# A change to a kernel

A Trainium2 kernel in raw Bass. Each change is traced through the code before it is run; then its result is given, and at the end why.

## The inputs

From the reference program:

~~~python
kernel_name = 'mk_gnn_ffn_d1_gnn_r32_2986a3'
~~~

The reference program's inputs, by name, type and shape:

~~~text
x: float32 [10000, 768]
src: int32 [10000]
dst: int32 [10000]
L0_gnn_W1: float32 [768, 2048]
L0_gnn_a1_src: float32 [4, 512]
L0_gnn_a1_dst: float32 [4, 512]
L0_gnn_b1: float32 [2048]
L0_gnn_W2: float32 [2048, 768]
L0_gnn_a2_src: float32 [1, 768]
L0_gnn_a2_dst: float32 [1, 768]
L0_gnn_b2: float32 [768]
L0_ffn_w_fc: float32 [96, 768]
L0_ffn_b_fc: float32 [96]
L0_ffn_w_proj: float32 [768, 96]
L0_ffn_b_proj: float32 [768]
L0_ffn_alpha_e: float32 [3]
L0_ffn_alpha_r: float32 [3]
~~~

## The kernel

This version passes the check below. Parts that the changes do not touch are left out, as marked.

~~~python
from contextlib import ExitStack
import numpy as np
import concourse.bass as bass
from concourse import mybir
ALU = mybir.AluOpType
ACT = mybir.ActivationFunctionType
AX = mybir.AxisListType
F32 = mybir.dt.float32
F16 = mybir.dt.float16
I32 = mybir.dt.int32
N = 10000
E = 10000
D = 768
HEADS, HID = 4, 512
DH = HEADS * HID
F = 96
DC = D // 128
KC = DH // 128
EP, EC = 128, 79
FULL, TAIL = E // EC, E % EC
SN = 500
NS = N // SN
TN = 125
NT = SN // TN
WN = 50
NW = N // WN
# ... lines 27 to 33 stand in the diff
OE = 128
# ... lines 35 to 38 left out
        self.count, self.step = N // nodes, nodes // WN
LAYER1 = Plan(WN, WE, NW + 1)
LAYER2 = Plan(OT, OE, 2 * (NW + 1))
TABLE = LAYER2.chunks + LAYER2.count + 1
FAR = 1.0e6
LOW = -1.0e30
SX = 2.0 ** 11
SA = 2.0 ** 14
W2C = D + 4
W2 = D + 2
EPS = 1e-5
class Chain:
    def __init__(self, eng, sem, base=0):
        self.eng, self.sem, self.base, self.n = eng, sem, base, 0
    def put(self, ins):
        self.n += 1
        return ins.then_inc(self.sem, 1)
    def wait(self):
        self.eng.wait_ge(self.sem, self.base + self.n)
    def link(self, ins):
        self.put(ins)
        self.wait()
class Mem:
    def __init__(self, nc, ctx, tag):
        self.nc, self.ctx, self.tag, self.sems = nc, ctx, tag, []
        ctx.callback(self.free_semaphores)
    def free_semaphores(self):
        self.nc.clear_and_free_semaphores(self.sems)
        self.nc.all_engine_barrier()
    def sb(self, name, shape, dt=F32):
        return self.ctx.enter_context(self.nc.sbuf_tensor(f"{self.tag}_{name}", shape, dt))
    def ps(self, name, shape, dt=F32):
        return self.ctx.enter_context(self.nc.psum_tensor(f"{self.tag}_{name}", shape, dt))
    def sem(self, name):
        self.sems.append(self.nc.alloc_semaphore(f"{self.tag}_{name}"))
        return self.sems[-1]
def row_parts(rows):
    cut = rows // 16 * 16
    return [(0, cut), (cut, rows)] if rows % 16 else [(0, rows)]
def persistent(nc, ctx, c):
    c.ident = ctx.enter_context(nc.sbuf_tensor("ident", [128, 128], F32))
    c.ones = ctx.enter_context(nc.sbuf_tensor("ones", [128, 128], F32))
    c.table = ctx.enter_context(nc.sbuf_tensor("table", [1, TABLE], I32))
def layer_weights(nc, ctx, c):
    c.b1 = ctx.enter_context(nc.sbuf_tensor("b1c", [128, KC], F32))
    c.b1s = ctx.enter_context(nc.sbuf_tensor("b1s", [128, KC], F32))
    c.scale = ctx.enter_context(nc.sbuf_tensor("scale", [128, 16], F32))
    c.w1h, c.w1l = (ctx.enter_context(nc.sbuf_tensor(n, [128, DC, DH], F16)) for n in ("w1h", "w1l"))
    c.w2h, c.w2l = (ctx.enter_context(nc.sbuf_tensor(n, [128, KC, W2C], F16)) for n in ("w2h", "w2l"))
def stage_constants(nc, c):
    with ExitStack() as ctx:
# ... lines 90 to 93 left out
        def _(pool):
            nc.gpsimd.memset(c.ident[:], 0.0).then_inc(zeroed, 1)
            nc.gpsimd.memset(c.ones[:], 1.0).then_inc(done, 1)
            pool.wait_ge(zeroed, 1)
            nc.gpsimd.affine_select(out=c.ident[:], in_=c.ident[:], compare_op=ALU.not_equal, fill=1.0, base=0,
                                    pattern=[[-1, 128]], channel_multiplier=1).then_inc(done, 1)
# ... lines 100 to 137 stand in the diff
            with eng.Fori(1, NJ - 1) as j:
# ... lines 139 to 142 left out
        def within(s, lo=0, hi=NS):
            return lo <= s < hi if isinstance(s, int) else True
        @block.sync
        def _(sp):
            def hold(sem, value):
                sp.wait_ge(sem, value)
# ... lines 149 to 208 stand in the diff
                    q.put(nc.vector.bn_aggr(mv[:, b, t], stats[:, t].rearrange("p a b -> p (a b)")))
                q.wait()
                nc.vector.tensor_scalar(ve[:, b], mv[:, b, :, 1], EPS, None, ALU.add).then_inc(var_ready, 1)
            def refine(u, b):
                q = Chain(dve, chain, PER * u + 3 * NT)
                dve.wait_ge(pow_ready, u + 1)
# ... lines 215 to 250 stand in the diff
                dve.wait_ge(w1_in[k], 16)
                for side, a in ((0, asrc), (1, adst)):
                    for h in range(HEADS):
                        cols = slice(h * HID, h * HID + HID)
                        at = side * HEADS + h
                        if ch.n >= 2:
                            dve.wait_ge(v_chain, ch.n - 1)
# ... lines 258 to 329 stand in the diff
        self.nc, self.c, self.io, self.dst, self.loaded = nc, c, io, dst, loaded
        self.raw = m.sb("wraw", [128, KC * W2C])
# ... lines 332 to 338 left out
        self.edges, self.before = m.sb("edges", [EP, NW // 8, EC]), m.sb("before", [EP, NW])
# ... lines 340 to 343 left out
        self.pm, self.pb = m.ps("pm", [4, 128]), m.ps("pb", [128, 4])
        self.pw = m.ps("pw", [1, NW])
        self.b_in, self.w1_in, self.w2_in, self.a_in = (m.sem(n) for n in ("b_in", "w1_in", "w2_in", "a_in"))
# ... lines 347 to 350 left out
        self.scale_ready, self.hi, self.lo = m.sem("scale_ready"), m.sem("hi"), m.sem("lo")
# ... lines 352 to 367 left out
        step = n // self.PIECES
        hi, lo = (flat(c.w1h), flat(c.w1l)) if which == 0 else (flat(c.w2h), flat(c.w2l))
# ... lines 370 to 373 left out
        for which in range(2):
# ... lines 375 to 388 left out
        ch = Chain(dve, self.steps)
# ... lines 390 to 392 left out
        part = NW // 8
# ... lines 394 to 440 left out
        for i, hi, lo, raw in self.parts(0):
# ... lines 442 to 456 left out
        for i, hi, lo, raw in self.parts(1):
# ... lines 458 to 465 left out
LOWS = 128
HIGHS = -(-N // LOWS)
BF16 = mybir.dt.bfloat16
class Match:
    SIDES = (("src", 1, 4), ("dst", 2, 3))
    def __init__(self, nc, c, m, table, src, dst, gsrc, gdst):
        self.nc, self.c, self.table = nc, c, table
# ... lines 473 to 488 left out
        self.rows = [m.ps(f"rows{b}", [EP, 512]) for b in range(2)]
# ... lines 490 to 536 left out
        for i, (side, at, n) in enumerate(self.items):
# ... lines 538 to 570 left out
    def tensor(self, pe):
# ... lines 572 to 593 left out
        for i, (side, at, n) in enumerate(self.items):
            if i >= 2:
                pe.wait_ge(self.apart_ready, i - 1)
            for k in range(n):
                ins = pe.matmul(self.spread[i % 2][:, k], self.pick[:, at + k:at + k + 1].broadcast_to([EC, LOWS]),
# ... lines 599 to 603 left out
def stage_softmax(nc, c, io, table, rec, heads, extra=None, matched=False, tag="sm"):
    H = heads
    with ExitStack() as ctx:
# ... lines 607 to 613 stand in the diff
        raw, l, ls = (m.sb(n, [EP, H, EC]) for n in ("raw", "l", "ls"))
# ... lines 615 to 622 left out
        loaded, init = m.sem("loaded"), m.sem("init")
        got_src, got_dst = m.sem("got_src"), m.sem("got_dst")
        chain, edge_ready, turned, carry_ready, back = (m.sem(n) for n in ("chain", "edge_ready", "turned",
                                                                         "carry_ready", "back"))
        shifted, exps, record_ready, stored = (m.sem(n) for n in ("shifted", "exps", "record_ready", "stored"))
# ... lines 628 to 669 left out
        def _(dve):
# ... lines 671 to 742 left out
            nc.vector.memset(raw[:], 0.0).then_inc(shifted, 1)
            dve.wait_ge(exps, 2)
            scan(a, cont, ex, ALU.mult, ALU.add, 0.0, False)
            scan(b, pen_l, a, ALU.add, ALU.max, LOW, True)
# ... lines 747 to 752 stand in the diff
            for h in range(H):
                ch.put(nc.vector.tensor_tensor(record[:, :, 4 + h], exs[:, h], first[:], ALU.mult))
            ch.wait()
            nc.vector.memset(raw[:], 0.0).then_inc(record_ready, 1)
# ... lines 757 to 766 left out
        def _(pe):
# ... lines 768 to 771 left out
            for n in range(4):
                pe.wait_ge(edge_ready, n + 1)
                pe.transpose(pe_t[0:H, 0, 0:EP], edge[:, 0], c.ident[0:EP, 0:EP])
                pe.transpose(pe_t[0:H, 1, 0:EP], edge[:, 1], c.ident[0:EP, 0:EP]).then_inc(turned, 1)
# ... lines 776 to 783 stand in the diff
    return range(at, at + 2) if 0 <= at < WPS else range(0)
# ... lines 785 to 796 left out
def windows_with_extras(eng, c, plan, first, count, chunk, any_of_them=None):
# ... lines 798 to 809 left out
    for half in range(2):
        sp.dma_start(slots[XE * half:XE * half + XE, :], rec[bass.ds(start, XE), :]).then_inc(sem, 16)
def extra_slot_math(nc, ch, plan, slots, rel, far, off, idx, idx_ready, w, heads):
# ... lines 813 to 816 left out
    nc.vector.tensor_tensor(idx[nodes, :], slots[nodes, 9:10], far[nodes, :], ALU.add).then_inc(idx_ready, 1)
    ch.put(nc.vector.tensor_copy(w[edges, :], slots[edges, 0:heads]))
    ch.link(nc.vector.tensor_scalar(w[nodes, :], slots[nodes, 4:4 + heads], slots[nodes, 8:9], None, ALU.subtract))
def stage_layers(nc, c, io, dr):
    with ExitStack() as ctx:
# ... lines 822 to 828 stand in the diff
        is_edge, is_self = m.sb("is_edge", [128, 1]), m.sb("is_self", [128, 1])
# ... lines 830 to 834 left out
        near = m.sb("near", [128, 2, WN], F16)
# ... lines 836 to 842 stand in the diff
        xw, xwh, xwl = m.sb("xw", [128, HEADS]), m.sb("xwh", [128, HEADS], F16), m.sb("xwl", [128, HEADS], F16)
# ... lines 844 to 846 left out
        (init, posed, slots_in, idx_ready, mask_ready, looked, a_ready, z_done, zh_ready, zl_ready, p1_done, ex_ready,
         y_ready, g_ready, gh_ready, gl_ready, tile_done, h2a, h2b, chain, setup, held, paused,
         xslots_free, xslots_in, xidx_ready, xgathered, xa_ready, xz_done, xz_added, xchain) = (m.sem(n) for n in (
             "init", "posed", "slots_in", "idx_ready", "mask_ready", "looked", "a_ready", "z_done", "zh_ready", "zl_ready",
             "p1_done", "ex_ready", "y_ready", "g_ready", "gh_ready", "gl_ready", "tile_done", "h2a", "h2b", "chain",
# ... lines 852 to 858 stand in the diff
            return tile[:, 2 * k:2 * k + 2, :, WN * i:WN * i + WN].rearrange("p k h n -> p (k h) n")
        @block.sync
        def _(sp):
            def load_slots(q, first):
                if not first:
# ... lines 864 to 869 stand in the diff
                load_extra_slots(nc, sp, c, LAYER1, dr.rec1, xslots, xslots_in, w, k)
            def body(s, first, last):
# ... lines 872 to 874 left out
                sp.dma_start(dr.x1[strip, :], io["x"][strip, :]).then_inc(x_copied, 16)
                for t in range(NT):
                    sp.wait_ge(h2a, NT * s + t + 1)
# ... lines 878 to 886 stand in the diff
            sp.wait_ge(init, 3)
            load_slots(0, True)
            windows_with_extras(sp, c, LAYER1, 0, WPS, extra_chunk)
            body(0, True, False)
# ... lines 891 to 898 stand in the diff
            nc.gpsimd.iota(posi[:], pattern=[[1, 128]], base=-WE, channel_multiplier=0).then_inc(posed, 1)
            nc.gpsimd.iota(idx[:, 0:1], pattern=[[0, 1]], base=-WE, channel_multiplier=1).then_inc(posed, 1)
            def hold(sem, value):
                pool.wait_ge(sem, value)
                pool.sem_inc(held, 1)
            pool.wait_ge(posed, 2)
            def gather(q, first):
                hold(idx_ready, q + 1)
# ... lines 907 to 917 stand in the diff
            with pool.Fori(1, NS) as q:
                gather(q, False)
                windows_with_extras(pool, c, LAYER1, WPS * q, WPS, extra_chunk)
# ... lines 921 to 927 stand in the diff
# ... lines 928 to 936 left out
            for i in range(WPS):
# ... lines 938 to 940 left out
                for h in range(HEADS):
                    ch.put(nc.vector.tensor_copy(slots[:, i, h:h + 1], is_self[:]))
# ... lines 943 to 951 stand in the diff
                qc.put(nc.vector.tensor_tensor(rel[:], slots[:, :, 9], woff[:], ALU.add))
                qc.link(nc.vector.tensor_tensor(own[:], slots[:, :, 10], wself[:], ALU.add))
                qc.put(nc.vector.tensor_scalar(woff[:], woff[:], step_off[:, 0:1], None, ALU.add))
                qc.put(nc.vector.tensor_scalar(wself[:], wself[:], step_self[:, 0:1], None, ALU.add))
# ... lines 956 to 961 stand in the diff
                nc.vector.tensor_scalar(mask[:, i % 2], pos[:], rel[:, i:i + 1], None, ALU.is_equal).then_inc(mask_ready, 1)
            def weights(qc, q):
# ... lines 964 to 984 left out
            def extra_chunk(i, w, k):
                xc = Chain(dve, xchain, XPER * k)
                dve.wait_ge(xslots_in, 32 * k + 32)
                extra_slot_math(nc, xc, LAYER1, xslots, xrel, xfar, xoff[:, bass.ds(i, 1)], xidx, xidx_ready, xw, HEADS)
                xc.put(nc.vector.tensor_scalar(near[:, 0], pos[:, WE:], xrel[:, 0:1], None, ALU.is_equal))
# ... lines 990 to 996 stand in the diff
                nc.vector.tensor_tensor(al[:, 0], m_, of(xwl), ALU.mult).then_inc(xa_ready, 1)
                dve.wait_ge(xz_done, k + 1)
                for j in range(3):
# ... lines 1000 to 1002 left out
                    part, total = as_window(ex[:, 0]), as_window(y[:, 0])
# ... lines 1004 to 1016 left out
            def elu_low(s, k):
                dve.wait_ge(gh_ready, KC * s + k + 1)
                nc.vector.tensor_tensor(gl[:, k, 0:SN], y[:, k % 2], gh[:, k, 0:SN], ALU.subtract).then_inc(gl_ready, 1)
            def body(s, first, last):
# ... lines 1021 to 1026 stand in the diff
                        elu_low(s, k - 1)
# ... lines 1028 to 1031 left out
                    if k == ROWS_CHUNK + 1:
                        qc.wait()
                    for i in masks_beside(k):
# ... lines 1035 to 1058 stand in the diff
                assert last or qc.n == per, qc.n
            qc = Chain(dve, setup, ch.n)
            slot_math(qc, 0, True)
            qc.wait()
            for i in range(WPS):
                window_mask(0, i, True)
# ... lines 1065 to 1071 stand in the diff
            assert qc.n == per, qc.n
# ... lines 1073 to 1079 left out
        def _(act):
            def high_parts(q, i):
                for k in range(3):
# ... lines 1083 to 1088 stand in the diff
                    if not (first and k < 2):
# ... lines 1090 to 1093 left out
                    nc.scalar.activation(y[:, k % 2], p, ACT.Identity, bias=c.b1s[:, k:k + 1], scale=c.scale[:, 9:10])\
# ... lines 1095 to 1103 stand in the diff
                nc.scalar.activation(gh[:, k, 0:SN], y[:, k % 2], ACT.Copy).then_inc(gh_ready, 1)
# ... lines 1105 to 1111 stand in the diff
                body(s, False, False)
            body(NS - 1, False, True)
        @block.tensor
        def _(pe):
            pe.wait_ge(init, 2)
            def look_up(q, i):
                pe.wait_ge(mask_ready, WPS * q + i + 1)
# ... lines 1119 to 1131 stand in the diff
                        pe.wait_ge(zl_ready, 3 * (WPS * q + i - 1) + k + 1)
                    for d in (2 * k, 2 * k + 1):
# ... lines 1134 to 1140 stand in the diff
                ins.then_inc(xz_done, 1)
# ... lines 1142 to 1201 left out
        slots, rows, acc = m.sb("slots", [128, REC]), m.sb("rows", [128, D]), m.sb("acc", [OT, D])
        rel, far, idx, w_ = m.sb("rel", [128, 1]), m.sb("far", [128, 1]), m.sb("idx", [128, 1], I32), m.sb("w", [128, 1])
        offi, off = m.sb("offi", [128, NO], I32), m.sb("off", [128, NO])
        posi, pos, att = m.sb("posi", [128, 128], I32), m.sb("pos", [128, 128]), m.sb("att", [128, 128])
        pa, pb = m.ps("pa", [128, 512]), m.ps("pb", [128, D - 512])
# ... lines 1207 to 1269 left out
GT = 10
# ... lines 1271 to 1276 left out
ROWS_AT, LOOKS_AT, WEIGHTS_AT, REST_AT = 3, 4, 7, 9
# ... lines 1278 to 1295 left out
        xt = m.sb("xt", [128, 2, DC, OT])
        rows = m.sb("rows", [OE, GT, D])
        slots = m.sb("slots", [OE, GT, REC])
        rel, far, woff, rel_now, w_now = (m.sb(n, [OE, GT]) for n in ("rel", "far", "woff", "rel_now", "w_now"))
# ... lines 1300 to 1305 left out
        stats, mv = m.sb("stats", [OT, 2, 2, 6]), m.sb("mv", [OT, 2, 2])
        ve, nm, rough, sq, rstd, shift = (m.sb(n, [OT, 2]) for n in ("ve", "nm", "rough", "sq", "rstd", "shift"))
# ... lines 1308 to 1324 left out
        gathered = [m.sem(f"gathered{b}") for b in range(GT)]
# ... lines 1326 to 1396 left out
            def hold(sem, value):
                pool.wait_ge(sem, value)
                pool.sem_inc(held, 1)
# ... lines 1400 to 1647 left out
def build(nc, ins, out):
# ... lines 1649 to 1662 stand in the diff
            stage_layers(nc, c, io, dr)
        stage_softmax(nc, c, io, dr.logit2, dr.rec2, 1, matched=True, tag="sm2")
        stage_extra_rows(nc, c, io, dr)
        stage_output(nc, c, io, dr)
def kernel(**inputs):
# ... lines 1668 to 1670 left out
    arrays, ins = {}, {}
    for name, value in inputs.items():
        a = np.ascontiguousarray(value)
        arrays[f"in_{name}_dram"] = a
        ins[name] = nc.dram_tensor(f"in_{name}_dram", a.shape, mybir.dt.from_np(a.dtype), kind="ExternalInput").ap()
# ... lines 1676 to 1679 left out
~~~

## The check

Each version is built for the chip and then run in the instruction-level simulator with its race detector on. The run must end, and the outputs must be finite and agree with the reference within bounds. A version can fail by a data race, a semaphore race, a deadlock, NaN or inf, wrong values, a read of memory that it has not written, or a refusal by the build. The simulator fills memory that was never written with NaN and refuses most reads of bytes that still belong to an earlier tile.

## Change 1, to the kernel above

~~~diff
--- before.py
+++ after.py
@@ -27,7 +27,7 @@
 WPS = SN // WN
 WE = 128 - WN
 XE = 64
-REC = 12
+REC = 16
 MAX_CHUNKS = E // XE + 1
 PAD = 128
 OT = 100
@@ -100,38 +100,33 @@
             pool.wait_ge(done, 2)
 NB = 4
 NJ = NS // NB
-POOL_LOWS = (1, 3)
-def stage_normalise(nc, c, io, dr):
+TW1 = 2 * HEADS + 2
+def stage_logits(nc, c, io, dr):
     with ExitStack() as ctx:
-        m = Mem(nc, ctx, "nrm")
+        m = Mem(nc, ctx, "lgt")
         w1 = m.sb("w1", [128, DC, DH])
         asrc, adst = m.sb("asrc", [128, DH]), m.sb("adst", [128, DH])
         junk = m.sb("junk", [128, 2, HID])
-        v1 = m.sb("v1", [128, DC, 2 * HEADS])
-        xb = m.sb("xb", [TN, NB, NT, D])
-        parts = m.sb("parts", [TN, NB, NT, 2, D], F16)
-        stats = m.sb("stats", [TN, NT, 2, 6])
-        mv = m.sb("mv", [TN, NB, NT, 2])
+        v1, vsum = m.sb("v1", [128, DC, 2 * HEADS]), m.sb("vsum", [TN, 2 * HEADS])
+        x = m.sb("x", [TN, NB, NT, D])
+        stats, mv = m.sb("stats", [TN, NT, 2, 6]), m.sb("mv", [TN, NB, NT, 2])
         ve, rough, rstd = (m.sb(n, [TN, NB, NT]) for n in ("ve", "rough", "rstd"))
         sq, spare, power = m.sb("sq", [TN, NT]), m.sb("spare", [1, 1]), m.sb("power", [TN, NT])
         xt = m.sb("xt", [128, 2, DC, 128])
-        logit = m.sb("logit", [TN, NB, NT, 2 * HEADS])
+        shift = m.sb("shift", [TN, NT, 2 * HEADS])
+        table = m.sb("table", [TN, NB, NT, TW1])
         pt = [m.ps(f"pt{i}", [128, 2, 512]) for i in range(2)]
-        pl = [m.ps(f"pl{i}", [2 * HEADS, NT, 128]) for i in range(2)]
-        pb = [m.ps(f"pb{i}", [TN, NT, 2 * HEADS]) for i in range(2)]
-        turned_logits = m.sb("turned_logits", [2 * HEADS, 2, NT, 128])
-        weights, v_chain, init, held = m.sem("weights"), m.sem("v_chain"), m.sem("init"), m.sem("held")
-        xin, stored, logits_out = ([m.sem(f"{n}{b}") for b in range(NB)] for n in ("xin", "stored", "logits_out"))
-        held_pe, w1_in = m.sem("held_pe"), [m.sem(f"w1_in{k}") for k in range(DC)]
-        chain, var_ready, pow_ready = m.sem("chain"), m.sem("var_ready"), m.sem("pow_ready")
-        xs_ready, hi_ready, lo_ready, pool_lo_ready = (m.sem(n) for n in ("xs_ready", "hi_ready", "lo_ready", "pool_lo_ready"))
-        turned, xt_ready, logits_done, row_ready, turned_back, logit_ready = (m.sem(n) for n in (
-            "turned", "xt_ready", "logits_done", "row_ready", "turned_back", "logit_ready"))
+        pd = [m.ps(f"pd{i}", [TN, NT, 2 * HEADS]) for i in range(2)]
+        pv = m.ps("pv", [TN, 2 * HEADS])
+        weights, v_chain, vsum_done, vsum_ready, init = (m.sem(n) for n in ("weights", "v_chain", "vsum_done", "vsum_ready", "init"))
+        w1_in = [m.sem(f"w1_in{k}") for k in range(DC)]
+        xin, stored = ([m.sem(f"{n}{b}") for b in range(NB)] for n in ("xin", "stored"))
+        held, chain, var_ready, pow_ready, rstd_ready = (m.sem(n) for n in ("held", "chain", "var_ready", "pow_ready", "rstd_ready"))
+        turned, xt_ready, dots_done, table_chain, table_ready = (m.sem(n) for n in (
+            "turned", "xt_ready", "dots_done", "table_chain", "table_ready"))
         block = ctx.enter_context(nc.Block())
         x_rows = io["x"].rearrange("(s p t) d -> s p t d", p=TN, t=NT)
-        t_rows = dr.parts.rearrange("(s p t) d -> s p (t d)", p=TN, t=NT)
-        l_rows = dr.logit1.rearrange("(s p t) d -> s p (t d)", p=TN, t=NT)
-        VECTOR_LOWS = [t for t in range(NT) if t not in POOL_LOWS]
+        t_rows = dr.logit1.rearrange("(s p t) w -> s p (t w)", p=TN, t=NT)
         def rounds(eng, step):
             for b in range(NB):
                 step(b, b, 0)
@@ -149,60 +144,52 @@
                 sp.sem_inc(held, 1)
             def load(s, b):
                 for lo, hi in row_parts(TN):
-                    sp.dma_start(xb[lo:hi, b], x_rows[s, lo:hi]).then_inc(xin[b], 16)
-            def store_logits(s, b):
-                hold(logit_ready, s + 1)
+                    sp.dma_start(x[lo:hi, b], x_rows[s, lo:hi]).then_inc(xin[b], 16)
+            def store(s, b):
+                hold(table_ready, s + 1)
                 for lo, hi in row_parts(TN):
-                    sp.dma_start(l_rows[s, lo:hi], logit[lo:hi, b].rearrange("p t k -> p (t k)")).then_inc(logits_out[b], 16)
+                    sp.dma_start(t_rows[s, lo:hi], table[lo:hi, b].rearrange("p t w -> p (t w)")).then_inc(stored[b], 16)
             def step(s, b, j):
-                hold(hi_ready, NT * s + NT)
-                hold(lo_ready, len(VECTOR_LOWS) * (s + 1))
-                hold(pool_lo_ready, len(POOL_LOWS) * (s + 1))
-                for lo, hi in row_parts(TN):
-                    sp.dma_start(t_rows[s, lo:hi], parts[lo:hi, b].rearrange("p t k d -> p (t k d)")).then_inc(stored[b], 16)
                 if within(s + NB):
                     hold(turned, NT * s + NT)
+                    hold(var_ready, s + 1)
                     load(s + NB, b)
                 if within(s - 2):
-                    store_logits(s - 2, (b - 2) % NB)
-            load(0, 0)
+                    store(s - 2, (b - 2) % NB)
             for tile, src in ((asrc, "a1_src"), (adst, "a1_dst")):
                 sp.dma_start(tile[:], io[src].rearrange("(a h) d -> a (h d)", a=1).broadcast_to([128, DH])).then_inc(weights, 16)
             for k in range(DC):
                 sp.dma_start(w1[:, k], io["W1"][128 * k:128 * k + 128, :]).then_inc(w1_in[k], 16)
-            for b in range(1, NB):
+            for b in range(NB):
                 load(b, b)
             rounds(sp, step)
-            store_logits(NS - 2, NB - 2)
-            store_logits(NS - 1, NB - 1)
+            store(NS - 2, NB - 2)
+            store(NS - 1, NB - 1)
             for b in range(NB):
                 sp.wait_ge(stored[b], 32 * NJ)
-                sp.wait_ge(logits_out[b], 32 * NJ)
         @block.gpsimd
         def _(pool):
             nc.gpsimd.memset(power[:], -0.5).then_inc(init, 1)
             pool.wait_ge(init, 2)
             def rough_rstd(u, b):
                 pool.wait_ge(var_ready, u + 1)
+                if within(u, NB):
+                    pool.wait_ge(rstd_ready, u + 1 - NB)
                 nc.gpsimd.tensor_tensor(rough[:, b], ve[:, b], power[:], ALU.pow).then_inc(pow_ready, 1)
             def step(s, b, j):
-                for t in POOL_LOWS:
-                    pool.wait_ge(hi_ready, NT * s + t + 1)
-                    nc.gpsimd.tensor_tensor(parts[:, b, t, 1], xb[:, b, t], parts[:, b, t, 0], ALU.subtract)\
-                        .then_inc(pool_lo_ready, 1)
                 if within(s + 1):
                     rough_rstd(s + 1, (b + 1) % NB)
             rough_rstd(0, 0)
             rounds(pool, step)
         @block.vector
         def _(dve):
-            PER = 2 * NT + NT + 4
+            PER = 2 * NT + NT + 3
             def statistics(u, b, j):
                 q = Chain(dve, chain, PER * u)
                 dve.wait_ge(xin[b], 32 * (j + 1))
                 for t in range(NT):
                     for half in range(2):
-                        q.put(nc.vector.bn_stats(stats[:, t, half], xb[:, b, t, half * (D // 2):(half + 1) * (D // 2)]))
+                        q.put(nc.vector.bn_stats(stats[:, t, half], x[:, b, t, half * (D // 2):(half + 1) * (D // 2)]))
                 q.wait()
                 nc.vector.memset(spare[:], 0.0)
                 for t in range(NT):
@@ -215,36 +202,33 @@
                 q.link(nc.vector.tensor_tensor(sq[:], rough[:, b], rough[:, b], ALU.mult))
                 q.link(nc.vector.tensor_tensor(sq[:], sq[:], ve[:, b], ALU.mult))
                 q.link(nc.vector.tensor_scalar(sq[:], sq[:], -0.5 * SX, 1.5 * SX, ALU.mult, ALU.add))
-                q.link(nc.vector.tensor_tensor(rstd[:, b], rough[:, b], sq[:], ALU.mult))
-            def copy_logits(s, b, j):
-                dve.wait_ge(turned_back, s + 1)
+                nc.vector.tensor_tensor(rstd[:, b], rough[:, b], sq[:], ALU.mult).then_inc(rstd_ready, 1)
+            def finish(s, b, j):
+                q = Chain(dve, table_chain, 2 * s)
+                dve.wait_ge(rstd_ready, s + 1)
+                if within(s, 1):
+                    dve.wait_ge(table_ready, s)
                 if within(s, NB):
-                    dve.wait_ge(logits_out[b], 32 * j)
-                nc.vector.tensor_copy(logit[:, b], pb[b % 2][:]).then_inc(logit_ready, 1)
-            def copy_rows(s, b):
-                dve.wait_ge(logits_done, NT * s + NT)
-                if within(s, 2):
-                    dve.wait_ge(turned_back, s - 1)
-                nc.vector.tensor_scalar(turned_logits[:, b % 2, :, 0:TN], pl[b % 2][:, :, 0:TN], 1.0 / SX, None, ALU.mult)\
-                    .then_inc(row_ready, 1)
+                    dve.wait_ge(stored[b], 32 * j)
+                q.put(nc.vector.tensor_tensor(shift[:], mv[:, b, :, 0:1].broadcast_to([TN, NT, 2 * HEADS]),
+                                              vsum[:].rearrange("p (a h) -> p a h", a=1).broadcast_to([TN, NT, 2 * HEADS]),
+                                              ALU.mult))
+                nc.vector.tensor_copy(table[:, b, :, 2 * HEADS], mv[:, b, :, 0])
+                nc.vector.tensor_copy(table[:, b, :, 2 * HEADS + 1], rstd[:, b])
+                q.wait()
+                dve.wait_ge(dots_done, NT * s + NT)
+                q.link(nc.vector.tensor_tensor(shift[:], pd[b % 2][:], shift[:], ALU.subtract))
+                nc.vector.scalar_tensor_tensor(out=table[:, b, :, 0:2 * HEADS], in0=shift[:], scalar=1.0 / SX,
+                                               in1=rstd[:, b].rearrange("p (t a) -> p t a", a=1).broadcast_to([TN, NT, 2 * HEADS]),
+                                               op0=ALU.mult, op1=ALU.mult).then_inc(table_ready, 1)
             def step(s, b, j):
-                for t in range(NT):
-                    nc.vector.tensor_scalar(xb[:, b, t], xb[:, b, t], mv[:, b, t, 0:1], rstd[:, b, t:t + 1], ALU.subtract,
-                                            ALU.mult).then_inc(xs_ready, 1)
                 if within(s + 1):
                     statistics(s + 1, (b + 1) % NB, j + (b + 1) // NB)
-                for t in VECTOR_LOWS:
-                    dve.wait_ge(hi_ready, NT * s + t + 1)
-                    nc.vector.tensor_tensor(parts[:, b, t, 1], xb[:, b, t], parts[:, b, t, 0], ALU.subtract).then_inc(lo_ready, 1)
                 if within(s - 1):
-                    copy_rows(s - 1, (b - 1) % NB)
+                    finish(s - 1, (b - 1) % NB, j - (b < 1))
                 if within(s + 1):
                     refine(s + 1, (b + 1) % NB)
-                if within(s - 2):
-                    copy_logits(s - 2, (b - 2) % NB, j - (b < 2))
             nc.vector.memset(xt[:], 0.0).then_inc(init, 1)
-            statistics(0, 0, 0)
-            refine(0, 0)
             ch = Chain(dve, v_chain)
             dve.wait_ge(weights, 32)
             for k in range(DC):
@@ -258,72 +242,58 @@
                         ch.put(nc.vector.tensor_tensor_reduce(
                             out=junk[:, ch.n % 2], in0=w1[:, k, cols], in1=a[:, cols], scale=1.0, scalar=0.0,
                             op0=ALU.mult, op1=ALU.add, accum_out=v1[:, k, at:at + 1]))
+            dve.wait_ge(vsum_done, 1)
+            nc.vector.tensor_copy(vsum[:], pv[:]).then_inc(vsum_ready, 1)
+            statistics(0, 0, 0)
+            refine(0, 0)
+            dve.wait_ge(vsum_ready, 1)
             rounds(dve, step)
-            copy_rows(NS - 1, NB - 1)
-            copy_logits(NS - 2, NB - 2, NJ - 1)
-            copy_logits(NS - 1, NB - 1, NJ - 1)
+            finish(NS - 1, NB - 1, NJ - 1)
         @block.scalar
         def _(act):
-            def step(s, b, j):
-                for t in range(NT):
-                    act.wait_ge(xs_ready, NT * s + t + 1)
-                    if t == 0 and within(s, NB):
-                        act.wait_ge(stored[b], 32 * j)
-                    nc.scalar.activation(parts[:, b, t, 0], xb[:, b, t], ACT.Copy).then_inc(hi_ready, 1)
-                    if t:
-                        copy_turned(s, t - 1)
-                    elif within(s, 1):
-                        copy_turned(s - 1, NT - 1)
             def copy_turned(s, t):
                 act.wait_ge(turned, NT * s + t + 1)
                 if within(s, 1) or t >= 2:
-                    act.wait_ge(logits_done, NT * s + t - 1)
+                    act.wait_ge(dots_done, NT * s + t - 1)
                 nc.scalar.activation(xt[:, t % 2, :, 0:TN].rearrange("p (g c) n -> p g c n", g=2),
                                      pt[t % 2][:, :, 0:3 * 128].rearrange("p g (c n) -> p g c n", n=128)[:, :, :, 0:TN],
                                      ACT.Copy).then_inc(xt_ready, 1)
+            def step(s, b, j):
+                for t in range(NT):
+                    copy_turned(s, t)
             act.wait_ge(init, 2)
             rounds(act, step)
-            copy_turned(NS - 1, NT - 1)
         @block.tensor
         def _(pe):
-            def turn(s, b, t):
-                pe.wait_ge(xs_ready, NT * s + t + 1)
+            def turn(s, b, t, j):
+                if t == 0:
+                    pe.wait_ge(xin[b], 32 * (j + 1))
                 if within(s, 1) or t >= 2:
                     pe.wait_ge(xt_ready, NT * s + t - 1)
                 for k in range(DC):
                     o = pt[t % 2][:, k // 3, 128 * (k % 3):128 * (k % 3) + TN]
-                    ins = pe.transpose(o, xb[:, b, t, 128 * k:128 * k + 128], c.ident[0:TN, 0:TN])
+                    ins = pe.transpose(o, x[:, b, t, 128 * k:128 * k + 128], c.ident[0:TN, 0:TN])
                 ins.then_inc(turned, 1)
-            def logits(s, b, t):
+            def dots(s, b, t):
                 pe.wait_ge(xt_ready, NT * s + t + 1)
                 if t == 0 and within(s, 2):
-                    pe.wait_ge(row_ready, s - 1)
+                    pe.wait_ge(table_ready, s - 1)
                 for k in range(DC):
-                    ins = pe.matmul(pl[b % 2][:, t, 0:TN], v1[:, k], xt[:, t % 2, k, 0:TN], start=(k == 0), stop=(k == DC - 1))
-                ins.then_inc(logits_done, 1)
-            def turn_back(s, b):
-                pe.wait_ge(row_ready, s + 1)
-                if within(s, 2):
-                    pe.wait_ge(logit_ready, s - 1)
-                pe.sem_inc(held_pe, 1)
-                for t in range(NT):
-                    ins = pe.transpose(pb[b % 2][:, t], turned_logits[:, b % 2, t, 0:TN], c.ident[0:2 * HEADS, 0:2 * HEADS])
-                ins.then_inc(turned_back, 1)
+                    ins = pe.matmul(pd[b % 2][:, t], xt[:, t % 2, k, 0:TN], v1[:, k], start=(k == 0), stop=(k == DC - 1))
+                ins.then_inc(dots_done, 1)
             def step(s, b, j):
                 for t in range(NT):
-                    turn(s, b, t)
-                    if t >= 2:
-                        logits(s, b, t - 2)
+                    turn(s, b, t, j)
+                    if t:
+                        dots(s, b, t - 1)
                     elif within(s, 1):
-                        logits(s - 1, (b - 1) % NB, NT - 2 + t)
-                    if t == 2 and within(s, 2):
-                        turn_back(s - 2, (b - 2) % NB)
+                        dots(s - 1, (b - 1) % NB, NT - 1)
             pe.wait_ge(v_chain, 2 * HEADS * DC)
+            for k in range(DC):
+                ins = pe.matmul(pv[:], c.ones[:, 0:TN], v1[:, k], start=(k == 0), stop=(k == DC - 1))
+            ins.then_inc(vsum_done, 1)
             rounds(pe, step)
-            logits(NS - 1, NB - 1, NT - 2)
-            logits(NS - 1, NB - 1, NT - 1)
-            turn_back(NS - 2, NB - 2)
-            turn_back(NS - 1, NB - 1)
+            dots(NS - 1, NB - 1, NT - 1)
 class Weights:
     PIECES = 4
     def __init__(self, nc, c, io, m, dst, loaded):
@@ -607,7 +577,8 @@
         m = Mem(nc, ctx, tag)
         src, dst = m.sb("src", [EP, EC], I32), m.sb("dst", [EP, EC], I32)
         prev, nxt = m.sb("prev", [EP, EC], I32), m.sb("nxt", [EP, EC], I32)
-        gsrc, gdst = m.sb("gsrc", [EP, EC, 2 * H]), m.sb("gdst", [EP, EC, 2 * H])
+        width = table.shape[1]
+        gsrc, gdst = m.sb("gsrc", [EP, EC, width]), m.sb("gdst", [EP, EC, width])
         record = m.sb("record", [EP, EC, REC])
         pads = m.sb("pads", [E + PAD - EP * EC, REC])
         first, cont, pen_f, pen_l = (m.sb(n, [EP, EC]) for n in ("first", "cont", "pen_f", "pen_l"))
@@ -747,6 +718,9 @@
             ch.link(nc.vector.tensor_tensor(b[:], b[:], exs[:], ALU.add))
             ch.link(nc.vector.tensor_scalar(b[:], b[:], 1e-16, None, ALU.add))
             ch.link(nc.vector.reciprocal(a[:], b[:]))
+            if width > 2 * H:
+                ch.put(nc.vector.tensor_copy(record[:, :, 11:13], gsrc[:, :, 2 * H:2 * H + 2]))
+                ch.put(nc.vector.tensor_copy(record[:, :, 13:15], gdst[:, :, 2 * H:2 * H + 2]))
             by_head = lambda lo: record[:, :, lo:lo + H].rearrange("p c h -> p h c")
             ch.put(nc.vector.tensor_tensor(by_head(0), ex[:], a[:], ALU.mult))
             ch.link(nc.vector.tensor_tensor(exs[:], exs[:], a[:], ALU.mult))
@@ -776,8 +750,9 @@
                 pe.wait_ge(carry_ready, n + 1)
                 pe.transpose(pe_b[0:EP, 0:H], edge_t[:, 0], c.ident[0:H, 0:H]).then_inc(back, 1)
 ROWS_CHUNK, MASKS_CHUNK, WEIGHTS_CHUNK = 4, 5, 12
+EARLY_ROWS = {8: 0, 10: 1}
 STEPS = NT * KC
-XPER = 19
+XPER = 25
 AT_STEP = {1 + 6 * i: i for i in range(WPS)}
 def masks_beside(k):
     at = 2 * (k - MASKS_CHUNK)
@@ -822,7 +797,11 @@
         m = Mem(nc, ctx, "lay")
         zh, zl = (m.sb(n, [128, DC, HEADS, SN], F16) for n in ("zh", "zl"))
         gh, gl = (m.sb(n, [128, KC, SN + 4], F16) for n in ("gh", "gl"))
-        rows = m.sb("rows", [128, 2, 2 * D], F16)
+        raw = m.sb("raw", [128, 2, D])
+        rows_lo = raw[:].rearrange("p b d -> p (b d)").bitcast(F16).rearrange("p (b d) -> p b d", b=2)
+        rows_hi = m.sb("rows_hi", [128, 2, D], F16)
+        mean, scale, bias = (m.sb(n, [128, WPS]) for n in ("mean", "scale", "bias"))
+        xscale, xmean = m.sb("xscale", [128, 1]), m.sb("xmean", [128, 1])
         slots = m.sb("slots", [128, WPS, REC])
         rel, far, own = m.sb("rel", [128, WPS]), m.sb("far", [128, WPS]), m.sb("own", [128, WPS])
         woff, wself = m.sb("woff", [128, WPS]), m.sb("wself", [128, WPS])
@@ -836,7 +815,7 @@
         w, wh, wl = m.sb("w", [128, WPS, HEADS]), m.sb("wh", [128, WPS, HEADS], F16), m.sb("wl", [128, WPS, HEADS], F16)
         ah, al = (m.sb(n, [128, 2, HEADS, WN], F16) for n in ("ah", "al"))
         ex, y = m.sb("ex", [128, 2, SN]), m.sb("y", [128, 2, SN])
-        h2 = m.sb("h2", [128, 2, W2C])
+        h2 = m.sb("h2", [128, W2C])
         b2 = m.sb("b2", [128, W2C])
         xslots, xoff = m.sb("xslots", [128, REC]), m.sb("xoff", [128, WPS])
         xrel, xfar, xidx = m.sb("xrel", [128, 1]), m.sb("xfar", [128, 1]), m.sb("xidx", [128, 1], I32)
@@ -852,7 +831,8 @@
              "setup", "held", "paused",
              "xslots_free", "xslots_in", "xidx_ready", "xgathered", "xa_ready", "xz_done", "xz_added", "xchain"))
         gathered = [m.sem(f"gathered{b}") for b in range(2)]
-        h2_out = [m.sem(f"h2_out{b}") for b in range(2)]
+        h2_out, scale_ready, hi_done, normed, lo_done, xrows_ready = (m.sem(n) for n in (
+            "h2_out", "scale_ready", "hi_done", "normed", "lo_done", "xrows_ready"))
         b2_in, x_copied = m.sem("b2_in"), m.sem("x_copied")
         block = ctx.enter_context(nc.Block())
         def window_shape(tile, k, i):
@@ -864,6 +844,9 @@
                     sp.wait_ge(a_ready, WPS * q)
                 for i in range(WPS // 2 if first else WPS):
                     load_records(sp, c, LAYER1, dr.rec1, slots, slots_in, WPS * q + i, i)
+                sp.dma_start(slots[WE:128, :, 11:13],
+                             dr.logit1[bass.ds(SN * q, SN), 2 * HEADS:TW1].rearrange("(i p) w -> p i w", p=WN),
+                             allow_slow_non_contiguous=True).then_inc(slots_in, 16)
             def extra_chunk(i, w, k):
                 sp.wait_ge(xslots_free, k + 1)
                 sp.sem_inc(paused, 1)
@@ -878,9 +861,8 @@
                     sp.wait_ge(h2b, NT * s + t + 1)
                     for lo, hi in row_parts(TN):
                         node = SN * s + TN * t + lo
-                        sp.dma_start(dr.h2[bass.ds(node, hi - lo), :], h2[lo:hi, t % 2, 0:D]).then_inc(h2_out[t % 2], 16)
-                        sp.dma_start(dr.logit2[bass.ds(node, hi - lo), :], h2[lo:hi, t % 2, D:D + 2])\
-                            .then_inc(h2_out[t % 2], 16)
+                        sp.dma_start(dr.h2[bass.ds(node, hi - lo), :], h2[lo:hi, 0:D]).then_inc(h2_out, 16)
+                        sp.dma_start(dr.logit2[bass.ds(node, hi - lo), :], h2[lo:hi, D:D + 2]).then_inc(h2_out, 16)
                 if not last:
                     windows_with_extras(sp, c, LAYER1, WPS * (s + 1), WPS, extra_chunk)
             sp.dma_start(b2[:, 0:D], io["b2"].rearrange("(a d) -> a d", a=1).broadcast_to([128, D])).then_inc(b2_in, 16)
@@ -891,8 +873,7 @@
             with sp.Fori(1, NS - 1) as s:
                 body(s, False, False)
             body(NS - 1, False, True)
-            for b in range(2):
-                sp.wait_ge(h2_out[b], 64 * (NT // 2) * NS)
+            sp.wait_ge(h2_out, 64 * NT * NS)
             sp.wait_ge(x_copied, 16 * NS)
         @block.gpsimd
         def _(pool):
@@ -907,11 +888,11 @@
                 for i in range(WPS):
                     if not (first and i < 2):
                         hold(z_done, 3 * (WPS * q + i - 1))
-                    nc.gpsimd.indirect_dma_start(rows[:, i % 2, :], None, dr.parts[:, :], bass.IndirectOffsetOnAxis(
+                    nc.gpsimd.indirect_dma_start(raw[:, i % 2, :], None, io["x"][:, :], bass.IndirectOffsetOnAxis(
                         ap=idx[:, i:i + 1], axis=0), bounds_check=N - 1, oob_is_err=False).then_inc(gathered[i % 2], 16)
             def extra_chunk(i, w, k):
                 hold(xidx_ready, 2 * k + 2)
-                nc.gpsimd.indirect_dma_start(rows[:, 0, :], None, dr.parts[:, :], bass.IndirectOffsetOnAxis(
+                nc.gpsimd.indirect_dma_start(raw[:, 0, :], None, io["x"][:, :], bass.IndirectOffsetOnAxis(
                     ap=xidx[:, 0:1], axis=0), bounds_check=N - 1, oob_is_err=False).then_inc(xgathered, 16)
             gather(0, True)
             windows_with_extras(pool, c, LAYER1, 0, WPS, extra_chunk)
@@ -921,7 +902,7 @@
         @block.vector
         def _(dve):
             ch = Chain(dve, setup)
-            nc.vector.memset(rows[:], 0.0).then_inc(init, 1)
+            nc.vector.memset(raw[:], 0.0).then_inc(init, 1)
             nc.vector.memset(gh[:, :, SN:], 0.0).then_inc(init, 1)
             nc.vector.memset(b2[:, D:W2C], 0.0)
             nc.vector.memset(gl[:, :, SN:], 0.0)
@@ -943,9 +924,9 @@
                 ch.put(nc.vector.tensor_scalar(slots[:, i, 9:10], place[:], 0.0, None, ALU.max))
             ch.wait()
             nc.vector.memset(near[:], 0.0).then_inc(init, 1)
-            per = 10 + WPS
+            per = 13 + WPS
             def slot_math(qc, q, first):
-                dve.wait_ge(slots_in, 16 * WPS * (q + 1))
+                dve.wait_ge(slots_in, 16 * (WPS + 1) * (q + 1))
                 if not first:
                     for b in range(2):
                         dve.wait_ge(gathered[b], 16 * (WPS // 2) * q)
@@ -956,6 +937,17 @@
                 qc.put(nc.vector.tensor_scalar(xoff[:], xoff[:], float(-SN), None, ALU.add))
                 qc.link(nc.vector.tensor_scalar(far[:], rel[:], float(WN), FAR, ALU.is_ge, ALU.mult))
                 nc.vector.tensor_tensor(idx[:], own[:], far[:], ALU.add).then_inc(idx_ready, 1)
+                qc.put(nc.vector.tensor_copy(mean[:], slots[:, :, 11]))
+                qc.link(nc.vector.scalar_tensor_tensor(out=scale[:], in0=rel[:], scalar=float(WN), in1=slots[:, :, 12],
+                                                       op0=ALU.is_lt, op1=ALU.mult))
+                qc.link(nc.vector.scalar_tensor_tensor(out=bias[:], in0=mean[:], scalar=-1.0, in1=scale[:], op0=ALU.mult,
+                                                       op1=ALU.mult))
+                nc.vector.memset(far[:], 0.0).then_inc(scale_ready, 1)
+            def low_rows(rc, q, i):
+                at = raw[:, i % 2]
+                dve.wait_ge(hi_done, WPS * q + i + 1)
+                rc.link(nc.vector.tensor_scalar(at, at, mean[:, i:i + 1], scale[:, i:i + 1], ALU.subtract, ALU.mult))
+                nc.vector.tensor_tensor(rows_lo[:, i % 2, 0:D], at, rows_hi[:, i % 2], ALU.subtract).then_inc(lo_done, 1)
             def window_mask(q, i, first):
                 if not (first and i < 2):
                     dve.wait_ge(looked, WPS * q + i - 1)
@@ -990,7 +982,16 @@
                 xc.link(nc.vector.tensor_scalar(xwh[:], xw[:], SA, None, ALU.mult))
                 xc.link(nc.vector.scalar_tensor_tensor(out=xwl[:], in0=xw[:], scalar=SA, in1=xwh[:], op0=ALU.mult,
                                                        op1=ALU.subtract))
+                for part, at in ((slice(0, XE), 11), (slice(XE, 128), 13)):
+                    xc.put(nc.vector.tensor_copy(xmean[part], xslots[part, at:at + 1]))
+                    xc.put(nc.vector.scalar_tensor_tensor(out=xscale[part], in0=xrel[part], scalar=float(WN),
+                                                          in1=xslots[part, at + 1:at + 2], op0=ALU.is_lt, op1=ALU.mult))
+                xc.wait()
                 nc.vector.memset(xfar[:], 0.0).then_inc(xslots_free, 1)
+                dve.wait_ge(xgathered, 16 * k + 16)
+                xc.link(nc.vector.tensor_scalar(raw[:, 0], raw[:, 0], xmean[:, 0:1], xscale[:, 0:1], ALU.subtract, ALU.mult))
+                xc.link(nc.vector.tensor_copy(rows_hi[:, 0], raw[:, 0]))
+                nc.vector.tensor_tensor(rows_lo[:, 0, 0:D], raw[:, 0], rows_hi[:, 0], ALU.subtract).then_inc(xrows_ready, 1)
                 of = lambda t: t[:].rearrange("p (h a) -> p h a", a=1).broadcast_to([128, HEADS, WN])
                 m_ = near[:, 0:1, :].broadcast_to([128, HEADS, WN])
                 nc.vector.tensor_tensor(ah[:, 0], m_, of(xwh), ALU.mult)
@@ -1021,6 +1022,7 @@
                 q = s + 1
                 gc = Chain(dve, chain, KC * s)
                 qc = Chain(dve, setup, q * per + ch.n)
+                rc = Chain(dve, normed, WPS * q)
                 for k in range(KC):
                     elu(gc, s, k, first)
                     if k:
@@ -1035,24 +1037,27 @@
                         window_mask(q, i, False)
                     if k == WEIGHTS_CHUNK:
                         weights(qc, q)
+                    if k in EARLY_ROWS:
+                        low_rows(rc, q, EARLY_ROWS[k])
                     if k in (WEIGHTS_CHUNK + 1, WEIGHTS_CHUNK + 2):
                         spread(qc, q, k - WEIGHTS_CHUNK - 1, False)
                 elu_low(s, KC - 1)
                 extras = None if last else has_extras(dve, c, LAYER1, WPS * q, WPS)
                 for what, n in second_phase():
                     if what == "window" and not last:
+                        if 1 <= n < WPS - 1:
+                            low_rows(rc, q, n + 1)
                         low_parts(q, n)
                         if n + 2 < WPS:
                             spread(qc, q, n + 2, False)
                     if what == "tile":
                         dve.wait_ge(tile_done, NT * s + n + 1)
-                        if not (first and n < 2):
-                            dve.wait_ge(h2_out[n % 2], 64 * ((NT * s + n) // 2) if isinstance(s, int) else
-                                        64 * (NT // 2) * s + 64 * (n // 2))
+                        if not (first and n < 1):
+                            dve.wait_ge(h2_out, 64 * NT * s + 64 * n)
                         oa, ob = pm[2 * (n % 2)], pm[2 * (n % 2) + 1]
-                        nc.vector.scalar_tensor_tensor(out=h2[:, n % 2, 0:512], in0=oa[:], scalar=c.scale[:, 11:12],
+                        nc.vector.scalar_tensor_tensor(out=h2[:, 0:512], in0=oa[:], scalar=c.scale[:, 11:12],
                                                        in1=b2[:, 0:512], op0=ALU.mult, op1=ALU.add).then_inc(h2a, 1)
-                        nc.vector.scalar_tensor_tensor(out=h2[:, n % 2, 512:W2], in0=ob[:, 0:W2 - 512], scalar=c.scale[:, 11:12],
+                        nc.vector.scalar_tensor_tensor(out=h2[:, 512:W2], in0=ob[:, 0:W2 - 512], scalar=c.scale[:, 11:12],
                                                        in1=b2[:, 512:W2], op0=ALU.mult, op1=ALU.add).then_inc(h2b, 1)
                 if not last:
                     windows_with_extras(dve, c, LAYER1, WPS * q, WPS, extra_chunk, extras)
@@ -1065,7 +1070,11 @@
             weights(qc, 0)
             spread(qc, 0, 0, True)
             spread(qc, 0, 1, True)
+            rc = Chain(dve, normed)
+            low_rows(rc, 0, 0)
             for i in range(WPS):
+                if i + 1 < WPS:
+                    low_rows(rc, 0, i + 1)
                 low_parts(0, i)
                 if i + 2 < WPS:
                     spread(qc, 0, i + 2, True)
@@ -1083,6 +1092,12 @@
                     act.wait_ge(z_done, 3 * (WPS * q + i) + k + 1)
                     nc.scalar.activation(window_shape(zh, k, i), pz[k][:, 0:2 * HEADS * WN].rearrange("p (k n) -> p k n", n=WN),
                                          ACT.Copy, scale=1.0 / SA).then_inc(zh_ready, 1)
+            def high_rows(q, i):
+                if i < 2:
+                    act.wait_ge(scale_ready, q + 1)
+                act.wait_ge(gathered[i % 2], 16 * (WPS // 2) * q + 16 * (i // 2 + 1))
+                nc.scalar.activation(rows_hi[:, i % 2], raw[:, i % 2], ACT.Identity, bias=bias[:, i:i + 1],
+                                     scale=scale[:, i:i + 1]).then_inc(hi_done, 1)
             def body(s, first, last):
                 for k in range(KC):
                     act.wait_ge(p1_done, KC * s + k + 1)
@@ -1095,9 +1110,13 @@
                         .then_inc(y_ready, 1)
                     if k:
                         high(s, k - 1)
+                    if k in EARLY_ROWS and not last:
+                        high_rows(s + 1, EARLY_ROWS[k])
                 high(s, KC - 1)
                 for what, n in second_phase():
                     if what == "window" and not last:
+                        if 1 <= n < WPS - 1:
+                            high_rows(s + 1, n + 1)
                         high_parts(s + 1, n)
             def high(s, k):
                 act.wait_ge(g_ready, KC * s + k + 1)
@@ -1105,7 +1124,10 @@
             act.wait_ge(init, 3)
             for i in range(WPS // 2, WPS):
                 load_records(act, c, LAYER1, dr.rec1, slots, slots_in, i, i)
+            high_rows(0, 0)
             for i in range(WPS):
+                if i + 1 < WPS:
+                    high_rows(0, i + 1)
                 high_parts(0, i)
             body(0, True, False)
             with act.Fori(1, NS - 1) as s:
@@ -1119,13 +1141,14 @@
                 pe.matmul(look[:, i], mask[:, i % 2], slots[:, i, 4:9], start=True, stop=True).then_inc(looked, 1)
             def window_products(d, b):
                 o = pz[d // 2][:, d % 2 * HEADS * WN:(d % 2 + 1) * HEADS * WN]
-                high, low = (rows[:, b, part * D + 128 * d:part * D + 128 * d + 128] for part in range(2))
+                high, low = (part[:, b, 128 * d:128 * d + 128] for part in (rows_hi, rows_lo))
                 flat = lambda t: t[:, b].rearrange("p h n -> p (h n)")
                 pe.matmul(o, high, flat(ah), start=True, stop=False)
                 pe.matmul(o, high, flat(al), start=False, stop=False)
                 return pe.matmul(o, low, flat(ah), start=False, stop=True)
             def window(q, i, first):
-                pe.wait_ge(gathered[i % 2], 16 * (WPS // 2) * q + 16 * (i // 2 + 1))
+                pe.wait_ge(hi_done, WPS * q + i + 1)
+                pe.wait_ge(lo_done, WPS * q + i + 1)
                 pe.wait_ge(a_ready, WPS * q + i + 1)
                 for k in range(3):
                     if not (first and i == 0):
@@ -1134,7 +1157,7 @@
                         ins = window_products(d, i % 2)
                     ins.then_inc(z_done, 1)
             def extra_chunk(i, w, k):
-                pe.wait_ge(xgathered, 16 * k + 16)
+                pe.wait_ge(xrows_ready, k + 1)
                 pe.wait_ge(xa_ready, k + 1)
                 for d in range(DC):
                     ins = window_products(d, 0)
@@ -1649,14 +1672,13 @@
     io = {name.removeprefix("L0_gnn_").removeprefix("L0_ffn_"): ap for name, ap in ins.items()}
     dr, c = Names(), Names()
     dr.out = out
-    dr.parts = nc.dram_tensor("parts", [N, 2 * D], F16).ap()
-    dr.logit1, dr.logit2 = nc.dram_tensor("logit1", [N, 2 * HEADS], F32).ap(), nc.dram_tensor("logit2", [N, 2], F32).ap()
+    dr.logit1, dr.logit2 = nc.dram_tensor("logit1", [N, TW1], F32).ap(), nc.dram_tensor("logit2", [N, 2], F32).ap()
     dr.rec1, dr.rec2 = (nc.dram_tensor(f"rec{n}", [E + PAD, REC], F32).ap() for n in (1, 2))
     dr.h2, dr.x1 = nc.dram_tensor("h2", [N, D], F32).ap(), nc.dram_tensor("x1", [N, D], F32).ap()
     with ExitStack() as ctx:
         persistent(nc, ctx, c)
         stage_constants(nc, c)
-        stage_normalise(nc, c, io, dr)
+        stage_logits(nc, c, io, dr)
         with ExitStack() as big:
             layer_weights(nc, big, c)
             stage_softmax(nc, c, io, dr.logit1, dr.rec1, HEADS, extra=Weights, tag="sm1")
~~~

### Trace

1. Hunks in order.
   - `REC` goes from 12 to 16.
   - `stage_normalise` becomes `stage_logits`. `parts`, `pl`, `pb` and `turned_logits` go. `vsum`, `shift`, `table` [125,4,4,10], `pd` and `pv` come, with semaphores `vsum_done`, `vsum_ready`, `rstd_ready`, `dots_done`, `table_chain`, `table_ready`.
   - Softmax: `gsrc`/`gdst` widen to `table.shape[1]`; `record` columns 11:15 are written for layer 1.
   - `XPER` 19→25; `EARLY_ROWS` is new.
   - Layers: `raw` fp32 with `rows_lo` as a bitcast view of it, `rows_hi`, `mean`, `scale`, `bias`, `xscale`, `xmean`; `h2` is single; one `h2_out`.
   - One more `slots_in` DMA; gathers read `io["x"]` into `raw`.
   - `slot_math` grows (`per` 13+WPS); `low_rows`, `high_rows` and extra-chunk normalising are new; PE waits on `hi_done`, `lo_done`, `xrows_ready`.
   - `build`: `dr.parts` goes, `logit1` has 10 columns.

2. Start of `stage_logits`. Chain `v_chain` reaches 6*2*4 = 48, and PE waits for `2 * HEADS * DC` = 48. PE then writes `pv` from `c.ones[:, 0:TN]`, which `stage_constants` waited for. DVE waits `vsum_done` 1, copies, and waits `vsum_ready` 1 before `rounds`. DVE does not need PE before the 48, so there is no cycle.

3. Chain counts. `statistics` puts 8 `bn_stats` and 4 `bn_aggr` = 12; `refine` links 3, the fourth now on `rstd_ready`. 15 = `2*NT + NT + 3`, and `refine` starts at 3*NT = 12. `finish` puts one and links one, matching base `2 * s`.

4. x slots. SP reloads `x[b]` for s+4 after `turned` 4s+4 and `var_ready` s+1. The `ve` instruction follows `q.wait()` on all statistics, so both readers are done. Row parts of 125 are 112 and 13, hence 32 per load; `xin[b]` 32(j+1) matches on both DVE and PE.

5. Does `pd` get overwritten early? `dots(s,0)` waits `table_ready` s-1, so `finish(s-2)` has read that parity. `xt` and `pt` keep the two-back waits: copy waits `dots_done` 4s+t-1, turn waits `xt_ready` 4s+t-1. For s=5, t=0: 19 means tile 18 is done, the same parity. Accumulation groups on PE are sequential, so one `start` cannot clear an open group. Whether `pd0`, `pd1` and `pv` get separate banks depends on the allocator, since each is under a bank; the old `pb[0]`/`pb[1]` were equally small. The lines do not decide further.

6. `finish`. `shift` is written after `table_ready` s, so the former reader is done. `table[b]` waits `stored[b]` 32*j: at s=4, b=0 the call is `finish(3,3,0)`, a wait for 0; at s=5, `finish(4,0,1)` waits 32, one store. The two column copies have no increment, but the later `table_ready` comes from the same strict FIFO, with waits between. Tail: `finish(19,3,4)`, then SP stores 18 and 19; 32*5 per slot matches.

7. Cycle over stages? PE step s needs `finish(s-2)` at `dots(s,0)`. That runs in DVE step s-1, whose needs include x of s and `dots(s-2,3)`, issued at PE step s-1, t=0. SP step s stores s-2, whose `finish` is in DVE step s-1. All dependencies point backward. `rough[:, b]` reuse waits `rstd_ready` u+1-4, the right `refine`.

8. Arithmetic. The logit is (x·v − mean·Σv)·rstd·SX/SX, and column 9 keeps SX·rstd. The operands of `scalar_tensor_tensor` are SBUF; the subtraction has one PSUM input only. Legal.

9. Softmax. With `width` 10, columns 11:13 take the src mean and scale and 13:15 the dst. They are chained before `record_ready`. Column 15, and in layer 2 columns 11:15, need an initial write; that line is left out, as it was for old column 11. Growth is about 2.5 KiB and no total can be formed.

10. Slots. `slots_in` gains one DMA: 11*16 per q equals `16 * (WPS + 1) * (q + 1)`. Partitions WE:128 = 78..127 are 50 nodes, matching "(i p) w -> p i w" with p=50. The reload waits `a_ready` WPS*q, past the reads. `per`: three chained additions (`mean`, `scale`, `bias`), 13 correct.

11. Are `scale` and `bias` overwritten while ACT reads them? `slot_math(q+1)` comes after DVE's `low_rows(q,9)`, which waited `hi_done` 10q+10. Closed. The unchained `memset(far)` has a later writer only after `low_rows` has waited on ACT, which waited `scale_ready`.

12. The alias. `rows_lo[:, b, 0:D]` is the first 1536 bytes of `raw[:, b]`'s 3072. The subtraction reads fp32 element i at byte 4i and writes fp16 at 2i. Does it destroy input? The Trainium skill's VectorE page places the overlap hazard in the 2-port modes, and says `tensor_tensor` has none; with an fp32 input it also stays at 1×, ascending. Write byte 2i lies in element i/2, already read. Closed. The preceding `tensor_scalar` is exactly in place and linked through `normed`, 10 per q.

13. Skipped gather rows. An out-of-range index leaves old `raw`, where fp16 pairs are now read as fp32. Can they be NaN? An fp32 exponent of all ones needs an fp16 exponent of 31; the residuals are finite, so no. `scale` is 0 there through `is_lt`, `bias` is 0, and the result is 0. The first pass has `memset(raw[:])`.

14. Reuse of `raw`/`rows_hi`. Gather i holds `z_done` 3(10q+i-1), so window i-2 has finished, and PE waited for that window's `hi_done` and `lo_done`. `high_rows` then waits `gathered[i % 2]` 80q+16(i//2+1). For q=1, i=0: 96, the sixth on slot 0. Correct.

15. Deadlock in the first pass: ACT does high 0, high 1, parts 0, high 2. High 2 needs window 0's `z_done`, which needs low 0 and spread 0, both before. DVE does low 0, low 1, `low_parts(0)`, low 2; PE window 1 needs `zl_ready` of window 0, already issued. Steady state: early rows 0 and 1 at k=8 and k=10; DVE's low 0 follows `elu_low(7)`, and ACT's high 0 follows `high(s,7)`, with no mutual wait. For n=1..8 rows 2..9 follow the same order; n=8 gives row 9.

16. Last strip: ACT guards with `not last`; DVE's `if k in EARLY_ROWS` has no printed guard. The neighbouring `window_mask` and `weights` have none either, and the assertion `last or qc.n == per` allows an early exit in the omitted lines 1028–1031. Not decidable from print, though the assertion fits a skip.

17. Extra chunks. Four puts and two links added make 25. Partition halves 0:64 and 64:128 match between inputs. DVE waits `xgathered`, writes `rows_hi[:, 0]`, then `xrows_ready`; PE waits it. Earlier windows are finished because `low_parts(9)` preceded. `xslots_free` follows `xc.wait()`.

18. `h2`. Each tile sends 2 parts × 2 DMAs × 16 = 64; DVE waits 64*4*s+64*n, the final wait is 64*4*20. No later DMA can fill the count, since each needs the next `h2a`/`h2b`.

19. Layers space: `raw`+`rows_hi` 9216 against 6144 is +3072; `h2` −3088; mean, scale and bias 120, two scalars 8, slots 160, xslots 16. Net +288 bytes. The full total is near the usable size but omitted allocations prevent forming it.

20. Weighing: no printed line yields a fault. The riskiest access is `rows_lo` over `raw`, closed by `rc.link(...)`, `lo_done` and the `z_done` hold. Remaining doubt is the tight space and the record's initial write. The forecast is that it passes.

Verdict before the run: it passes the check (chance of passing: 73 in 100).

### Result

The version passed the check. It also gave the right result on a Trainium2 chip.

## Why change 1 passed

A near version failed with a data race:

~~~text
RaceCondition: Single-core race (core 0)
WRITE(lgt_shift) without proper synchronization with prior op READ(lgt_shift) which is DVE instruction #553, but this WRITE is only synchronized with DVE instructions through #552.
[cut]
~~~

From that version to this one:

~~~diff
--- before.py
+++ after.py
@@ -207,4 +207,6 @@
                 q = Chain(dve, table_chain, 2 * s)
                 dve.wait_ge(rstd_ready, s + 1)
+                if within(s, 1):
+                    dve.wait_ge(table_ready, s)
                 if within(s, NB):
                     dve.wait_ge(stored[b], 32 * j)
~~~

`shift` is one buffer without a slot index. Each `finish` ends by reading it (`in0=shift[:]`), and the next `finish` begins by overwriting it: `q.put(nc.vector.tensor_tensor(shift[:], ...`. Both run on VectorE. The reader signals only `table_ready`, since it stands outside the chain.

The near version lacks `dve.wait_ge(table_ready, s)`. What remains does not cover the reader: `rstd_ready` s+1 comes from `refine(s)`, issued before `finish(s-1)`; `stored[b]` at 32*j concerns the store four strips back. Inside `rounds` the links of `refine(s + 1)` stand after one `finish` and before the next, and their waits cover the reader. At the tail the last `step` has neither `refine` nor `statistics`, so `finish(NS - 1, NB - 1, NJ - 1)` follows `finish(NS - 2)` directly and only the wait after the linked subtraction is left. The message reports a write of `lgt_shift` against a read by DVE instruction #553, with synchronisation only through #552. Likely #553 is the closing `scalar_tensor_tensor` and #552 the linked subtraction before it. In the passing version `table_ready` s means `finish(s-1)` has read `shift`.

The rule, from the message, is that the checker wants the earlier reader covered by a wait, on it or on a later compute instruction of its engine, or by an explicit drain, even when both accesses are on one engine. The VectorE skill page says the next operation does not start until the pipe empties, yet withholds that as a visibility fence for a read after a write. Here the order is write after read, and at the tail no other VectorE compute instruction stands between the two; no chip run of the near version is shown, so harm on a chip stays open.

The trace in hindsight. The forecast was right. Step 6 decided it: "`shift` is written after `table_ready` s, so the former reader is done" is exactly the order that the near version lacks. Step 20 then ranked `rows_lo` over `raw` as riskiest instead; the near run points to `shift`.

Step 16 rested on left-out lines for the last strip's exit. Steps 5, 9 and 19 left banks, the record's first write and the space total open. The result settles that these did not make the check fail.

To carry over. When work moves into a function that reuses one scratch tile on every trip, find the semaphore that the tile's last reader increments and check that, before its first write, the next trip waits for it or for a later compute instruction of the reader's engine, or has an explicit drain, even on the same engine.
